# A change to a kernel

A Trainium2 kernel in raw Bass. Each change is traced through the code before it is run; then its result is given, and at the end why.

## The inputs

From the reference program:

~~~python
kernel_name = 'mk_lm_tower_d1_tok_ids1024_r4_af2e3e'
~~~

The reference program's inputs, by name, type and shape:

~~~text
x: int32 [16, 256]
L0_tok_w: float32 [50257, 256]
L0_attn_cos: float32 [512, 128]
L0_attn_sin: float32 [512, 128]
L0_attn_Wq: float32 [256, 1024]
L0_attn_Wk: float32 [256, 3072]
L0_attn_Wv: float32 [256, 3072]
L0_attn_Wb: float32 [256, 24]
L0_attn_Wa: float32 [256, 8]
L0_attn_A_log: float32 [8]
L0_attn_dt_bias: float32 [8]
L0_attn_conv_q: float32 [1024, 4]
L0_attn_conv_k: float32 [3072, 4]
L0_attn_conv_v: float32 [3072, 4]
L0_attn_Wg: float32 [256, 1024]
L0_attn_rms_weight: float32 [128]
L0_attn_Wo: float32 [1024, 256]
L0_ffn_router_w: float32 [8, 256]
L0_ffn_w1: float32 [8, 256, 1024]
L0_ffn_b1: float32 [8, 1024]
L0_ffn_w2: float32 [8, 1024, 256]
L0_ffn_b2: float32 [8, 256]
~~~

## The kernel

This version passes the check below. Parts that the changes do not touch are left out, as marked.

~~~python
from contextlib import ExitStack
import concourse.bass as bass
from concourse import mybir
ALU = mybir.AluOpType
ACT = mybir.ActivationFunctionType
F32 = mybir.dt.float32
BF16 = mybir.dt.bfloat16
I32 = mybir.dt.int32
AX_X = mybir.AxisListType.X
P = 128
B, T, D = 16, 256, 256
N = B * T
H, HD, NH, CS = 8, 128, 3, 4
KD_ = D // P
E, F = 8, 1024
CAP = -(-3 * N // (2 * E))
C = 32
NC_ = T // C
R = NH * C
CB = B * C
IT = H * NC_
LEVELS = 5
TT = 2 * NH + 1
QT = NH
GATE = TT
G_MIN = -104.0
# ... lines 27 to 35 stand in the diff
          rms_weight, wo, router_w, w1, b1, w2, b2, out):
    with ExitStack() as ctx:
        def sem(name):
            return ctx.enter_context(nc.semaphore(name))
        h_dram = nc.dram_tensor("h_dram", [N, D], F32, kind="Internal").ap()
        o_dram = nc.dram_tensor("o_dram", [H, P, B, T], F32, kind="Internal").ap()
        xe_dram = nc.dram_tensor("xe_dram", [TRASH + N, D], F32, kind="Internal").ap()
        ye_dram = nc.dram_tensor("ye_dram", [TRASH, D], F32, kind="Internal").ap()
        ident = ctx.enter_context(nc.sbuf_tensor("ident", [P, P], F32))
        with ExitStack() as attn:
# ... lines 46 to 49 left out
            t["glog"] = sb("glog", [C, (IT + 1) * B])
            t["beta"] = sb("beta", [R, IT * B])
            t["neg_eg"] = sb("neg_eg", [R, IT * B])
            t["keep"] = sb("keep", [P, IT + 1])
            t["start"] = sb("start", [P, IT + 1])
            t["tri"] = sb("tri", [C, C])
            t["suf3"] = sb("suf3", [C, P])
            t["ones"] = sb("ones", [P, P])
# ... lines 58 to 70 left out
def embed(nc, t, ident, x, w_tok, wb, wa, a_log, dt_bias, h_dram, xe_dram, sem):
    QN = 4
    QT_ = NT // QN
    with ExitStack() as ctx:
# ... lines 75 to 97 left out
        pg = ctx.enter_context(nc.psum_tensor("pg", [P, 2, 512], F32))
# ... lines 99 to 141 left out
        def _(pool):
            pool.wait_ge(s_ids, 16)
            for j in range(NT):
                pool.indirect_dma_start(rows[:, j, :], None, w_tok,
                                        bass.IndirectOffsetOnAxis(ap=ids[:, j:j + 1], axis=0)
                                        ).then_inc(s_rows[j // QT_], 16)
            cnt = [0]
            def step(ins):
                cnt[0] += 1
                ins.then_inc(s_cst, 1)
                pool.wait_ge(s_cst, cnt[0])
            def sel(ap, pattern, base, cm, op):
                step(pool.affine_select(out=ap, in_=ap, compare_op=op, fill=0.0, base=base,
# ... lines 155 to 181 left out
        def _(dve):
            done = [0]
            def step(ins):
                done[0] += 1
                ins.then_inc(s_v, 1)
# ... lines 187 to 198 left out
            for q in range(QN):
# ... lines 200 to 205 left out
                dve.tensor_scalar(stat[:, 2, qs], stat[:, 0, qs], 0.0, None, ALU.mult).then_inc(s_cent, 1)
                dve.wait_ge(s_sq, q + 1)
                dve.tensor_reduce(stat[:, 1, qs], sq[:, :, :], AX_X, ALU.add).then_inc(s_var, 1)
                dve.wait_ge(s_sd, q + 1)
                step(dve.reciprocal(stat[:, 3, qs], stat[:, 2, qs]))
                dve.tensor_tensor(xn[:, qs, :], xn[:, qs, :],
                                  stat[:, 3, qs].unsqueeze(2).to_broadcast([P, QT_, D]),
                                  ALU.mult).then_inc(s_xn, 1)
# ... lines 214 to 216 left out
            beta = t["beta"].rearrange("p (h m) -> p h m", h=H)
# ... lines 218 to 221 left out
            step(dve.tensor_tensor(s3[0], gt3[:, :, H * NH:].rearrange("p m h -> p h m"),
                                   dtb[:, :].unsqueeze(2).to_broadcast([C, H, P]), ALU.add))
            step(dve.tensor_scalar(soft[:, 1, :], soft[:, 0, :], -1.0, None, ALU.mult))
            dve.tensor_tensor(soft[:, 1, :], soft[:, 0, :], soft[:, 1, :], ALU.min).then_inc(s_gv, 1)
            dve.wait_ge(s_ga, 2)
            step(dve.tensor_scalar(soft[:, 3, :], soft[:, 2, :], 1.0, None, ALU.add))
            dve.tensor_scalar(soft[:, 4, :], soft[:, 3, :], -1.0, None, ALU.add).then_inc(s_gv, 1)
# ... lines 229 to 231 left out
            step(dve.reciprocal(soft[:, 2, :], soft[:, 3, :]))
            step(dve.tensor_tensor(soft[:, 4, :], soft[:, 4, :], soft[:, 2, :], ALU.mult))
            step(dve.tensor_tensor(soft[:, 4, :], soft[:, 4, :], soft[:, 1, :], ALU.add))
            step(dve.scalar_tensor_tensor(out=soft[:, 4, :], in0=soft[:, 0, :], scalar=0.0,
                                          in1=soft[:, 4, :], op0=ALU.max, op1=ALU.add))
            step(dve.tensor_scalar(expa[:, :], expa[:, :], -1.0, None, ALU.mult))
            step(dve.tensor_tensor(s3[4], s3[4], expa[:, :].unsqueeze(2).to_broadcast([C, H, P]),
                                   ALU.mult))
            dve.tensor_scalar(t["glog"][:, 0:n_gl], soft[:, 4, :], G_MIN, None, ALU.max).then_inc(s_gv, 1)
            dve.wait_ge(s_ga, 4)
            step(dve.tensor_scalar(t["beta"][:, :], t["beta"][:, :], 0.5, 0.5, ALU.mult, ALU.add))
            step(dve.reciprocal(t["beta"][:, :], t["beta"][:, :]))
            dve.wait_ge(s_eg, 2)
            step(dve.tensor_scalar(t["neg_eg"][:, :], t["neg_eg"][:, :], -1.0, None, ALU.mult))
            step(dve.memset(t["neg_eg"].rearrange("p (h m) -> p h m", h=H)[:, :, 0:B], 0.0))
# ... lines 247 to 252 left out
        def _(act):
# ... lines 254 to 258 left out
            for q in range(QN):
                qs = slice(q * QT_, (q + 1) * QT_)
# ... lines 261 to 271 left out
            act.activation(expa[:, :], alog[:, :], ACT.Exp).then_inc(s_ga, 1)
            act.wait_ge(s_gv, 1)
            act.activation(soft[:, 2, :], soft[:, 1, :], ACT.Exp).then_inc(s_ga, 1)
            act.wait_ge(s_ga, 2)
            act.activation(soft[:, 1, :], soft[:, 2, :], ACT.Ln, bias=one32[:, :]).then_inc(s_ga, 1)
            act.activation(t["beta"][:, :], t["beta"][:, :], ACT.Exp, scale=-1.0).then_inc(s_ga, 1)
            for m in range(2):
                act.wait_ge(s_g, NC_ + m + 1)
                act.activation(t["neg_eg"][:, m * 512:(m + 1) * 512], pg[0:R, m, :],
                               ACT.Exp).then_inc(s_eg, 1)
        @block.tensor
        def _(pe):
# ... lines 284 to 297 left out
            for c in range(NC_):
                if c >= 2:
                    pe.wait_ge(s_gc, c - 1)
                for k in range(KD_):
                    mm = pe.matmul(pg[0:C, c % 2, :], wab[:, k, :], t["xnT"][:, k, c, :],
                                   start=(k == 0), stop=(k == KD_ - 1))
                mm.then_inc(s_g, 1)
# ... lines 305 to 310 left out
def attention(nc, t, ident, wq, wk, wv, wg, conv_q, conv_k, conv_v, o_dram, sem):
    with ExitStack() as ctx:
        def sb(name, shape, dt=F32):
            return ctx.enter_context(nc.sbuf_tensor(name, shape, dt))
        w_h = sb("w_h", [P, KD_, TT + 1, P])
        cw = sb("cw", [P, TT, CS])
        raw = sb("raw", [P, TT, B, C + CS - 1])
        cv = sb("cv", [P, TT, B, C])
        kq = sb("kq", [P, B, NH + 1, C])
        vq = sb("vq", [P, B, NH, C])
        ksq = sb("ksq", [P, B, NH, C])
        qsq = sb("qsq", [P, CB])
        gtri = sb("gtri", [C, B, C])
        ed = sb("ed", [P, B, C])
        sdn = sb("sdn", [P, B])
        dt_ = sb("dt_", [R, B, NH + 1, C])
        up = sb("up", [P, B, NH + 1, C])
        u0 = sb("u0", [R, B, R])
# ... lines 329 to 332 left out
        state = sb("state", [P, B, HD])
        vs = sb("vs", [R, B, HD])
        kd = sb("kd", [R, B, HD])
        xs = sb("xs", [P, B, HD])
        gate_n = sb("gate_n", [P, CB])
        gate = sb("gate", [P, CB])
        osq = sb("osq", [P, CB])
        rt = sb("rt", [P, CB])
        og = sb("og", [P, CB])
        sm = sb("sm", [R, 6, B])
        sdec = sb("sdec", [P, B])
        tok = sb("tok", [C, 2, B])
        tok2 = sb("tok2", [C, B // 2, C])
        ps = lambda name, shape: ctx.enter_context(nc.psum_tensor(name, shape, F32))
        pj = ps("pj", [P, 2, 512])
        wa_ = ps("wa_", [P, 512])
        wb_ = ps("wb_", [P, 512])
        tb = ps("tb", [P, 2, 512])
        ta = ps("ta", [P, 2, 512])
        GW = [wa_, wb_]
        GT = [ta, tb]
        KKB = [wa_, wb_, tb[:, 0, :], tb[:, 1, :]]
# ... lines 355 to 366 stand in the diff
        NTOK = 4
        def lo_hi(ap3, lev, half):
            w = 1 << lev
            return ap3.rearrange("p b (m two w) -> p b m two w", two=2, w=w)[:, :, :, half, :]
        block = ctx.enter_context(nc.Block())
        @block.sync
        def _(sp):
            def load_head(h):
                for k in range(KD_):
                    rowsl = slice(k * P, (k + 1) * P)
                    for src, t0, n in ((wk, 0, NH), (wv, NH + 1, NH)):
                        v = src[rowsl, :].rearrange("p (i h c) -> p i h c", i=NH, h=H)
                        for i in range(NH):
                            sp.dma_start(w_h[:, k, t0 + i, :], v[:, i, bass.ds(h, 1), :].rearrange(
                                "p a c -> p (a c)")).then_inc(S["w"], 16)
                    for src, t0 in ((wq, QT), (wg, GATE)):
                        v = src[rowsl, :].rearrange("p (h c) -> p h c", h=H)
                        sp.dma_start(w_h[:, k, t0, :], v[:, bass.ds(h, 1), :].rearrange(
                            "p a c -> p (a c)")).then_inc(S["w"], 16)
                for src, t0, n in ((conv_k, 0, NH), (conv_q, QT, 1), (conv_v, NH + 1, NH)):
                    v = src.rearrange("(i h p) w -> p i h w", i=n, h=H)
# ... lines 388 to 397 stand in the diff
                    store(h, c, h * NC_ + c)
                load_head(h + 1)
                store(h, NC_ - 1, h * NC_ + NC_ - 1)
            with sp.Fori(0, NC_ - 1) as c:
# ... lines 402 to 408 stand in the diff
            def item(kind, a, base, k, it, chunk):
                bank = pj[:, k % 2, :]
                if not (it is None and k < 2):
                    pe.wait_ge(S["item_out"], base + k - 1)
# ... lines 413 to 420 stand in the diff
                        mm = pe.matmul(bank, w_h[:, h2, tile, :], chunk(h2),
                                       start=(h2 == 0), stop=(h2 == KD_ - 1))
                else:
                    src = kq if kind == "kn" else vq
                    for j in range(4):
# ... lines 426 to 431 stand in the diff
            with pe.Fori(0, IT) as it:
                base = it * NS + N0
                nxt = (it + 1) % NC_
                def chunk(h2):
                    return t["xnT"][:, h2, bass.ds(nxt, 1), :].rearrange("p a c -> p (a c)")
                todo = [(k, *s) for k, s in enumerate(STREAM)]
                def stream(n):
                    for _ in range(n):
                        k, kind, a = todo.pop(0)
                        if kind == "c" and a == 0:
                            pe.wait_ge(S["w"], wneed)
                        item(kind, a, base, k, it, chunk)
                wneed = ((it + 1) // NC_ + 1) * (16 * W_DMAS)
                pe.wait_ge(S["ksq"], it + 1)
                pe.wait_ge(S["state"], it * 4 + 1)
                for b in range(B):
# ... lines 448 to 466 stand in the diff
                                          yt[:, 8 * g + j, :], ident[0:R, 0:R])
                    mm.then_inc(S["z0t"], 1)
                stream(2)
                for lev in range(LEVELS):
                    last = lev == LEVELS - 1
                    for g in range(2):
# ... lines 473 to 476 left out
                        for j in range(8):
                            b = 8 * g + j
                            mm = pe.matmul(GW[g][0:R, j * R // 2:(j + 1) * R // 2], up[0:R, b, 0:NH, :],
                                           lo_hi(zt, lev, 0)[:, b], start=True, stop=True)
                        mm.then_inc(S["p2"], 1)
                    stream(N_AFTER[lev][0])
                    for g in range(2):
# ... lines 484 to 486 left out
                        for j in range(8):
# ... lines 488 to 492 left out
                            mm = pe.matmul(GW[g][0:R, j * R // 2:(j + 1) * R // 2], lhs, rhs,
                                           start=True, stop=True)
                        mm.then_inc(S["zn"], 1)
                    stream(N_AFTER[lev][1])
                    if not last:
                        for g in range(2):
                            pe.wait_ge(S["zadd"], 2 * LEVELS * it + 2 * lev + g + 1)
                            for j in range(8):
                                mm = pe.transpose(GT[g][0:R, j // 4, (j % 4) * P:(j % 4) * P + R],
                                                  zt[:, 8 * g + j, :], ident[0:R, 0:R])
                            mm.then_inc(S["ytt"], 1)
                assert not todo
                for g in range(4):
                    for j in range(4):
                        b = 4 * g + j
                        mm = pe.matmul(KSB[g][:, j * HD:(j + 1) * HD], kq[:, b, :, :],
                                       state[:, b, :], start=True, stop=True)
                    mm.then_inc(S["ks"], 1)
                for g in range(4):
# ... lines 512 to 518 left out
                    for j in range(4):
                        b = 4 * g + j
                        mm = pe.matmul(XB[g][0:R, j * HD:(j + 1) * HD], yt[:, b, :], vs[:, b, :],
                                       start=True, stop=True)
                    mm.then_inc(S["x"], 1)
                pe.wait_ge(S["qs"], 4 * (it + 1))
                pe.wait_ge(S["small"], NSM * (it + 1))
                for g in range(4):
                    pe.wait_ge(S["xo"], 4 * it + g + 1)
                    for j in range(4):
                        b = 4 * g + j
                        mm = pe.matmul(o_ps[:, b * C:(b + 1) * C], xs[:, b, :], up[:, b, NH, :],
                                       start=True, stop=True)
                mm.then_inc(S["o"], 1)
                for g in range(4):
                    for j in range(4):
                        b = 4 * g + j
                        mm = pe.matmul(SUB[g][:, j * HD:(j + 1) * HD], kd[:, b, :], xs[0:R, b, :],
                                       start=True, stop=True)
                    mm.then_inc(S["su"], 1)
                pe.wait_ge(S["oqs"], it + 1)
                pe.matmul(rms_ps, t["one_d"][:, :], osq[:, :], start=True, stop=True).then_inc(S["rms"], 1)
        @block.scalar
        def _(act):
            def item(kind, a, base, k, it):
                bank = pj[:, k % 2, :]
                nxt = 0 if it is None else it + 1
                act.wait_ge(S["item"], base + k + 1)
                if kind == "d":
                    if it is not None:
                        act.wait_ge(S["dt"], it + 1)
# ... lines 550 to 557 stand in the diff
                    act.copy(raw[:, a, :, CS - 1:], bank)
# ... lines 559 to 569 stand in the diff
                else:
                    for j in range(4):
                        b = 4 * a + j
                        ins = act.mul(vs[:, b, :], bank[0:R, j * HD:(j + 1) * HD], sm[:, 4, b:b + 1])
                ins.then_inc(S["item_out"], 1)
            def silu(tile, it):
                nxt = 0 if it is None else it + 1
# ... lines 577 to 582 stand in the diff
                silu(tile, None)
            with act.Fori(0, IT) as it:
                base = it * NS + N0
                todo = [(k, *s) for k, s in enumerate(STREAM)]
                def stream(n):
# ... lines 588 to 597 stand in the diff
                    act.wait_ge(S["z0t"], 2 * it + g + 1)
                    act.copy(zt[:, 8 * g:8 * g + 8, :],
                             GT[g][0:R, :, :].rearrange("p k (j r) -> p (k j) r", r=P)[:, :, 0:R]
                             ).then_inc(S["z0"], 1)
                stream(2)
                for lev in range(LEVELS):
                    stream(N_AFTER[lev][0])
                    stream(N_AFTER[lev][1])
# ... lines 606 to 619 left out
                act.wait_ge(S["qsq"], 2 * it + 1)
                for tile in range(NH):
                    silu(tile, it)
                act.wait_ge(S["o"], it + 1)
                act.activation(osq[:, :], o_ps, ACT.Square).then_inc(S["osq"], 1)
                for tile in range(NH, TT):
                    silu(tile, it)
                act.wait_ge(S["rms"], it + 1)
                act.activation(rt[:, :], rms_ps, ACT.Sqrt, bias=t["eps_rms"][:, :]).then_inc(S["rt"], 1)
        @block.vector
        def _(dve):
            def halo(keep, n):
                dve.tensor_scalar(raw[:, :, :, 0:CS - 1].rearrange("p t b w -> p (t b) w"),
                                  raw[:, :, :, C:].rearrange("p t b w -> p (t b) w"),
                                  keep, None, ALU.mult).then_inc(S["halo"], 1)
            def conv(tile, it):
                base = 0 if it is None else it * NS + N0
                k = (FIRST if it is None else STREAM).index(("c", tile))
                nxt = 0 if it is None else it + 1
                dve.wait_ge(S["item_out"], base + k + 1)
                for i in range(CS - 2, -1, -1):
                    n = nxt * NCV + (CS - 1) * tile + (CS - 2 - i)
                    if i < CS - 2:
                        dve.wait_ge(S["conv"], n)
# ... lines 644 to 674 stand in the diff
                    for j in range(4):
                        b = 4 * g + j
                        ins = dve.scalar_tensor_tensor(
                            out=up[0:R, b, :, :], in0=KKB[g][0:R, j * P:(j + 1) * P].rearrange(
# ... lines 679 to 684 stand in the diff
                    dve.wait_ge(S["u0"], 2 * it + g + 1)
                    dve.tensor_reduce(tok[:, 0, bs], u0[0:C, bs, C:2 * C], AX_X, ALU.add).then_inc(S["tok"], 1)
                    dve.tensor_reduce(tok[:, 1, bs], u0[C:2 * C, bs, 2 * C:], AX_X, ALU.add
                                      ).then_inc(S["tok"], 1)
                    dve.wait_ge(S["tok"], nt + 2)
                    dve.tensor_tensor(tok[:, 0, bs], tok[:, 0, bs], tok[:, 1, bs], ALU.mult
                                      ).then_inc(S["tok"], 1)
                    dve.wait_ge(S["tok"], nt + 3)
                    dve.tensor_tensor(tok2[:, :, :], tok[:, 0, bs].unsqueeze(2).to_broadcast([C, 8, C]),
                                      ident[0:C, 0:C].unsqueeze(1).to_broadcast([C, 8, C]), ALU.mult
                                      ).then_inc(S["tok"], 1)
                    dve.wait_ge(S["tok"], nt + 4)
                    dve.wait_ge(S["yi"], 2 * it + g + 1)
                    dve.tensor_tensor(yt[0:C, bs, 2 * C:], yt[0:C, bs, 2 * C:], tok2[:, :, :],
                                      ALU.add).then_inc(S["y0"], 1)
                conv(0, it)
                conv(1, it)
                for lev in range(LEVELS):
                    last = lev == LEVELS - 1
                    for g in range(2):
# ... lines 705 to 708 left out
                        if last:
                            w = C // 2
                            dve.tensor_tensor(
                                lo_hi(p2l, lev, 0)[:, 8 * g:8 * g + 8],
                                src.rearrange("p j (m w) -> p j m w", w=w),
                                mask.rearrange("p j (m w) -> p j m w", w=w), ALU.mult).then_inc(S["p2m"], 1)
                        else:
                            dve.tensor_tensor(p2[:, 8 * g:8 * g + 8, :], src, mask,
                                              ALU.mult).then_inc(S["p2m"], 1)
                    if lev == 0:
                        conv(2, it)
                    for g in range(2):
# ... lines 721 to 724 left out
                        dst = dst[:, 8 * g:8 * g + 8]
                        dve.tensor_tensor(
                            dst, GW[g][0:R, 0:4 * R].rearrange("p (j m w) -> p j m w", j=8, w=w), dst,
                            ALU.add).then_inc(S["zadd"], 1)
                    if lev < 4:
                        conv(lev + 3, it)
# ... lines 731 to 743 stand in the diff
                        b = 4 * g + j
                        ins = dve.scalar_tensor_tensor(
# ... lines 746 to 755 stand in the diff
                g = t["glog"][:, 0:B] if it is None else t["glog"][:, bass.ds((it + 1) * B, B)]
                pool.tensor_tensor(gtri[:, :, :], g.unsqueeze(2).to_broadcast([C, B, C]),
                                   t["tri"][:, :].unsqueeze(1).to_broadcast([C, B, C]),
                                   ALU.mult).then_inc(S["gtri"], 1)
            def make_dt(base, it):
                k = (FIRST if it is None else STREAM).index(("d", 0))
                pool.wait_ge(S["item_out"], base + k + 1)
                if it is not None:
                    pool.wait_ge(S["up"], 4 * (it + 1))
# ... lines 765 to 787 stand in the diff
                    pool.wait_ge(S["up"], 4 * it + 2 * g + 2)
# ... lines 789 to 809 stand in the diff
    GT_ = G * P
    with ExitStack() as ctx:
        def sb(name, shape, dt=F32):
            return ctx.enter_context(nc.sbuf_tensor(name, shape, dt))
        wo_s = sb("wo_s", [P, H, D])
        rw = sb("rw", [P, 1])
# ... lines 816 to 839 left out
        pr = [ctx.enter_context(nc.psum_tensor(f"pr{u}", [P, G, D], F32)) for u in range(2)]
        tp = ctx.enter_context(nc.psum_tensor("tp", [P, KD_, 512], F32))
        lp = ctx.enter_context(nc.psum_tensor("lp", [P, 512], F32))
        cp = ctx.enter_context(nc.psum_tensor("cp", [P, 512], F32))
# ... lines 844 to 846 left out
        s_c, s_ws, s_pr, s_hs, s_keep, s_v = (sem("c_" + n) for n in ("c", "ws", "pr", "hs", "keep", "v"))
# ... lines 848 to 860 left out
        def _(sp):
            sp.dma_start(wo_s[:, :, :], wo.rearrange("(h p) n -> p h n", h=H)).then_inc(s_w, 16)
            sp.dma_start(rw[:, :], rms_weight.unsqueeze(1)).then_inc(s_w, 16)
            def load(g, u):
                for hh in range(H):
                    src = o_dram[hh].rearrange("p (g b) t -> p g (b t)", b=GT_ // T)
                    sp.dma_start(o_in[:, u, hh, :], src[:, bass.ds(g, 1), :].rearrange(
                        "p a c -> p (a c)")).then_inc(s_in[u], 16)
                sp.dma_start(h_in[:, u, :, :], h_v[bass.ds(g, 1)].rearrange(
# ... lines 870 to 880 left out
        def _(pool):
            n = [0]
            def step(ins):
                n[0] += 1
                ins.then_inc(s_c, 1)
                pool.wait_ge(s_c, n[0])
            step(pool.memset(trif[:, :], 1.0))
            step(pool.affine_select(out=trif[:, :], in_=trif[:, :], compare_op=ALU.is_ge, fill=0.0, base=0,
                                    pattern=[[1, P]], channel_multiplier=-1))
            step(pool.iota(rank[:, :], [[-1, E]], base=E, channel_multiplier=0,
                           allow_small_or_imprecise_dtypes=True))
            step(pool.iota(ebase[:, :], [[CAP, E]], base=0, channel_multiplier=0,
                           allow_small_or_imprecise_dtypes=True))
            step(pool.iota(trash[:, :], [[P, NT]], base=TRASH, channel_multiplier=1,
                           allow_small_or_imprecise_dtypes=True))
            def body(g, u, more):
                pool.wait_ge(s_hs, g + 3)
                pool.sem_inc(s_passed, 1)
                pool.tensor_copy(k["h2"][:, bass.ds(g * G, G), :], hs[:, :, :]).then_inc(s_keep, 1)
                pool.wait_ge(s_slot, g + 1)
                pool.sem_inc(s_passed, 1)
                for j in range(G):
                    pool.indirect_dma_start(xe_dram, bass.IndirectOffsetOnAxis(ap=slot[:, u, j:j + 1], axis=0),
                                            xc[:, u, j, :], None).then_inc(s_scat, 16)
                pool.wait_ge(s_scat, g * (16 * G) + 16 * G)
                pool.sem_inc(s_sent, 1)
            groups(pool, body)
        @block.tensor
        def _(pe):
            def project(g, u):
                pe.wait_ge(s_in[u], GROUP_IN * (g // 2 + 1))
                pe.wait_ge(s_hs, g + 1)
                for j in range(G):
                    for hh in range(H):
                        mm = pe.matmul(pr[u][:, j, :], o_in[:, u, hh, j * P:(j + 1) * P], wo_s[:, hh, :],
                                       start=(hh == 0), stop=(hh == H - 1))
                mm.then_inc(s_pr, 1)
# ... lines 918 to 922 left out
            def body(g, u, more):
# ... lines 924 to 926 left out
                for kk in range(KD_):
                    for j in range(G):
                        mm = pe.transpose(tp[:, kk, j * P:(j + 1) * P], xc[:, u, j, kk * P:(kk + 1) * P],
                                          ident[:, :])
                mm.then_inc(s_tr, 1)
                pe.wait_ge(s_xt, g + 1)
                for j in range(G):
                    for kk in range(KD_):
                        mm = pe.matmul(lp[:, j * E:(j + 1) * E], xT[:, kk, j * P:(j + 1) * P], rt_w[:, kk, :],
                                       start=(kk == 0), stop=(kk == KD_ - 1))
                mm.then_inc(s_lg, 1)
# ... lines 938 to 942 left out
                for i in range(G):
                    mm = pe.matmul(cp[:, G * E:(G + 1) * E], onesb[:, :], ohb[:, i, :],
                                   start=(i == 0), stop=(i == G - 1))
                mm.then_inc(s_pos, 1)
            groups(pe, body)
        @block.scalar
        def _(act):
            act.wait_ge(s_w, 32)
            for hh in range(H):
                ins = act.mul(wo_s[:, hh, :], wo_s[:, hh, :], rw[:, 0:1])
            ins.then_inc(s_ws, 1)
            act.wait_ge(s_ws, 2)
            def body(g, u, more):
# ... lines 956 to 963 left out
                act.activation(ex[:, :, :], lg[:, :, :], ACT.Exp).then_inc(s_ex, 1)
            groups(act, body)
        @block.vector
        def _(dve):
            dve.sem_inc(s_hs, 2)
            dve.sem_inc(s_keep, 1)
            dve.sem_inc(s_sent, 2)
# ... lines 971 to 981 left out
            def body(g, u, more):
                m = [0]
                def step(ins):
                    m[0] += 1
                    ins.then_inc(s_v, 1)
# ... lines 987 to 990 left out
                dve.tensor_tensor(hs[:, :, :], pr[u][:, :, :], h_in[:, u, :, :], ALU.add).then_inc(s_hs, 1)
# ... lines 992 to 995 left out
                dve.tensor_tensor(xc[:, u, :, :], hs[:, :, :], bc(st[:, 0, :], D), ALU.add).then_inc(s_cen, 1)
                dve.wait_ge(s_sq, g + 1)
                dve.tensor_reduce(st[:, 1, :], sq[:, :, :], AX_X, ALU.add).then_inc(s_var, 1)
                dve.wait_ge(s_sd, g + 1)
                step(dve.reciprocal(st[:, 3, :], st[:, 2, :]))
                dve.tensor_tensor(xc[:, u, :, :], xc[:, u, :, :], bc(st[:, 3, :], D), ALU.mult).then_inc(s_xn, 1)
# ... lines 1002 to 1032 left out
                dve.tensor_tensor(slot[:, u, :], sc[:, 5, :], tr, ALU.add).then_inc(s_slot, 1)
                assert m[0] == NV, m[0]
            groups(dve, body)
def experts(nc, ident, w1, b1, w2, b2, xe_dram, ye_dram, sem):
    JT = CAP // P
    FT = F // P
    HALF = CAP // 2
    with ExitStack() as ctx:
# ... lines 1041 to 1051 left out
        tp = ctx.enter_context(nc.psum_tensor("d_tp", [P, 2, 512], F32))
        hp = ctx.enter_context(nc.psum_tensor("hp", [P, 4, 512], F32))
# ... lines 1054 to 1083 left out
        def _(pe):
            pe.wait_ge(s_one, 1)
            with pe.Fori(0, E // 2) as i:
                for u in range(2):
                    e = i * 2 + u
                    pe.wait_ge(s_in[u], i * NL + NL)
                    for q in range(NTR):
                        pe.wait_ge(s_xt, e * NTR + (q + 1))
                        for j4 in range(4):
                            kk, j = divmod(4 * q + j4, JT)
                            mm = pe.transpose(tp[:, q % 2, j4 * P:(j4 + 1) * P],
                                              xe[:, u, j, kk * P:(kk + 1) * P], ident[:, :])
                        mm.then_inc(s_tr, 1)
                    pe.wait_ge(s_xt, e * NTR + (NTR + 2))
                    for f in range(FT):
                        for half in range(2):
                            q = 2 * f + half
                            pe.wait_ge(s_g, e * NH2 + (q + 1))
                            for kk in range(KD_):
                                mm = pe.matmul(hp[:, q % 4, 0:HALF], w1s[:, u, kk, f * P:(f + 1) * P],
                                               xT[:, kk, half * HALF:(half + 1) * HALF],
                                               start=(kk == 0), stop=(kk == KD_ - 1))
                            mm.then_inc(s_h, 1)
# ... lines 1107 to 1115 left out
        def _(act):
            act.sem_inc(s_g, 4)
# ... lines 1118 to 1131 left out
        def _(dve):
            dve.memset(one[:, :], 1.0).then_inc(s_one, 1)
            dve.sem_inc(s_xt, 2)
            dve.sem_inc(s_ye, 2)
            for u in range(2):
                dve.sem_inc(s_out[u], 16)
# ... lines 1138 to 1148 left out
def combine(nc, k, ye_dram, out, sem):
    Q = 4
    QN = NT // Q
    with ExitStack() as ctx:
# ... lines 1153 to 1164 left out
        def _(dve):
            for q in range(Q):
                qs = slice(q * QN, (q + 1) * QN)
                dve.wait_ge(s_y[q], 16 * QN)
                dve.tensor_tensor(yr[:, qs, :], yr[:, qs, :],
                                  k["weight"][:, qs].unsqueeze(2).to_broadcast([P, QN, D]),
                                  ALU.mult).then_inc(s_m, 1)
                dve.wait_ge(s_m, q + 1)
                dve.tensor_tensor(yr[:, qs, :], yr[:, qs, :], k["h2"][:, qs, :], ALU.add).then_inc(s_a, 1)
# ... lines 1174 to 1198 left out
~~~

## The check

Each version is built for the chip and then run in the instruction-level simulator with its race detector on. The run must end, and the outputs must be finite and agree with the reference within bounds. A version can fail by a data race, a semaphore race, a deadlock, NaN or inf, wrong values, a read of memory that it has not written, or a refusal by the build. The simulator fills memory that was never written with NaN and refuses most reads of bytes that still belong to an earlier tile.

## Change 1, to the kernel above

~~~diff
--- before.py
+++ after.py
@@ -27,9 +27,9 @@
 LN_EPS, L2_EPS, RMS_EPS = 1e-5, 1e-6, 1e-5
 NT = N // P
 TRASH = E * CAP
-STREAM = [("c", 0), ("c", 1), ("d", 0), ("s", 0), ("kn", 0), ("c", 2), ("kn", 1), ("c", 3), ("kn", 2),
+STREAM = [("d", 0), ("c", 0), ("c", 1), ("c", 2), ("kn", 0), ("kn", 1), ("c", 3), ("kn", 2),
           ("kn", 3), ("c", 4), ("vn", 0), ("c", 5), ("vn", 1), ("c", 6), ("vn", 2), ("vn", 3), ("g", 0)]
-FIRST = [s for s in STREAM if s[0] in "dscg"]
+FIRST = [s for s in STREAM if s[0] in "dcg"]
 N0, NS = len(FIRST), len(STREAM)
 N_AFTER = [(1, 1), (1, 1), (1, 1), (1, 1), (1, 0)]
 def build(nc, x, w_tok, wq, wk, wv, wb, wa, a_log, dt_bias, conv_q, conv_k, conv_v, wg,
@@ -355,12 +355,12 @@
         KSB = [tb[:, 0, :], tb[:, 1, :], ta[:, 0, :], ta[:, 1, :]]
         XB = [wa_, wb_, tb[:, 0, :], tb[:, 1, :]]
         SUB = [ta[:, 1, :], wa_, wb_, tb[:, 0, :]]
-        o_ps, rms_ps, n_ps = ta[:, 0, :], tb[:, 1, :], ta[:, 1, :]
+        o_ps, rms_ps, n_ps, s_ps = ta[:, 0, :], tb[:, 1, :], ta[:, 1, :], ta[:, 1, B:2 * B]
         S = {n: sem("m_" + n) for n in (
             "w", "item", "item_out", "norm", "kkp", "z0t", "qs", "tok", "p2", "zn", "ytt", "ks", "x",
             "o", "su", "rms", "small", "up", "y0", "p2m", "zadd", "r", "state", "halo", "conv", "rr",
             "t1", "sn", "z0", "y", "xo", "silu", "osq", "oqs", "rt", "gtri", "dt", "ksq", "qsq",
-            "gate", "u0", "yi", "og", "stored", "passed")}
+            "gate", "dsum", "sdn", "u0", "yi", "og", "stored", "passed")}
         W_DMAS = 2 * 8 + 3
         NSM = 7
         NCV = (CS - 1) * TT
@@ -388,10 +388,10 @@
                     sp.dma_start(cw[:, t0:t0 + n, :], v[:, :, bass.ds(h, 1), :].rearrange(
                         "p i a w -> p i (a w)"), allow_slow_non_contiguous=True).then_inc(S["w"], 16)
             def store(h, c, it):
-                sp.wait_ge(S["og"], it + 1)
+                sp.wait_ge(S["og"], it + 2)
                 sp.dma_start(o_dram[bass.ds(h, 1), :, :, bass.ds(c * C, C)].rearrange("a p b t -> (a p) b t"),
                              og[:, :].rearrange("p (b t) -> p b t", b=B)).then_inc(S["stored"], 16)
-            sp.sem_inc(S["stored"], 16)
+            sp.sem_inc(S["stored"], 32)
             load_head(0)
             with sp.Fori(0, H - 1) as h:
                 with sp.Fori(0, NC_ - 1) as c:
@@ -402,7 +402,7 @@
                 store(H - 1, c, (H - 1) * NC_ + c)
             load_head(0)
             store(H - 1, NC_ - 1, IT - 1)
-            sp.wait_ge(S["stored"], 16 * (IT + 1))
+            sp.wait_ge(S["stored"], 16 * (IT + 2))
             sp.wait_ge(S["w"], 16 * W_DMAS * (H + 1))
         @block.tensor
         def _(pe):
@@ -413,8 +413,6 @@
                 if kind == "d":
                     pe.wait_ge(S["gtri"], 1 if it is None else it + 2)
                     mm = pe.matmul(bank, t["suf3"][:, :], gtri[:, :, :], start=True, stop=True)
-                elif kind == "s":
-                    mm = pe.matmul(bank[:, 0:B], t["ones"][0:C, :], gtri[:, :, C - 1], start=True, stop=True)
                 elif kind in "cg":
                     tile = a if kind == "c" else GATE
                     for h2 in range(KD_):
@@ -426,6 +424,11 @@
                         mm = pe.transpose(bank[0:R, j * HD:(j + 1) * HD],
                                           src[:, 4 * a + j, 0:NH, :], ident[:, :])
                 mm.then_inc(S["item"], 1)
+            def sum_chunk(nxt):
+                pe.wait_ge(S["gtri"], nxt + 1)
+                pe.matmul(s_ps, t["ones"][0:C, :], gtri[:, :, C - 1], start=True, stop=True
+                          ).then_inc(S["dsum"], 1)
+            sum_chunk(0)
             pe.wait_ge(S["w"], 16 * W_DMAS)
             for k, (kind, a) in enumerate(FIRST):
                 item(kind, a, 0, k, None, lambda h2: t["xnT"][:, h2, 0, :])
@@ -448,19 +451,24 @@
                     mm = pe.matmul(n_ps[0:R, b:b + 1], ksq[:, b, :, :], t["ones"][:, 0:1],
                                    start=True, stop=True)
                 mm.then_inc(S["norm"], 1)
+                sum_chunk(it + 1)
                 pe.wait_ge(S["silu"], (it + 1) * TT)
                 for g in range(4):
                     if g == 3:
                         pe.wait_ge(S["sn"], it + 1)
+                    else:
+                        pe.wait_ge(S["state"], it * 4 + 2 + g)
                     for j in range(4):
                         b = 4 * g + j
                         mm = pe.matmul(KKB[g][0:R, j * P:(j + 1) * P], kq[:, b, 0:NH, :],
                                        kq[:, b, :, :], start=True, stop=True)
                     mm.then_inc(S["kkp"], 1)
-                stream(6)
+                stream(5)
                 for g in range(2):
                     if g == 1:
                         stream(1)
+                    if g == 0:
+                        pe.wait_ge(S["sdn"], it + 2)
                     pe.wait_ge(S["y0"], 2 * it + g + 1)
                     for j in range(8):
                         mm = pe.transpose(GT[g][0:R, j // 4, (j % 4) * P:(j % 4) * P + R],
@@ -550,8 +558,6 @@
                         act.wait_ge(S["small"], NSM * (it + 1))
                     bias = t["start"][:, 0:1] if it is None else t["start"][:, bass.ds(nxt, 1)]
                     ins = act.activation(ed[:, :, :], bank, ACT.Exp, bias=bias)
-                elif kind == "s":
-                    ins = act.activation(sdn[:, :], bank[:, 0:B], ACT.Exp)
                 elif kind == "c":
                     if a == 0:
                         act.wait_ge(S["halo"], 1 if it is None else it + 2)
@@ -559,11 +565,11 @@
                     ins = act.mul(cv[:, a, :, :], bank, cw[:, a, CS - 1:CS])
                 elif kind == "g":
                     if it is not None:
-                        act.wait_ge(S["gate"], it + 1)
+                        act.wait_ge(S["gate"], it + 2)
                     ins = act.activation(gate_n[:, :], bank, ACT.Silu)
                 elif kind == "kn":
                     if a == 0:
-                        act.wait_ge(S["small"], NSM * it + 4)
+                        act.wait_ge(S["small"], NSM * (it + 1))
                     for j in range(4):
                         b = 4 * a + j
                         ins = act.mul(kd[:, b, :], bank[0:R, j * HD:(j + 1) * HD], sm[:, 3, b:b + 1])
@@ -577,6 +583,10 @@
                 act.wait_ge(S["conv"], nxt * NCV + (CS - 1) * (tile + 1))
                 dst = kq[:, :, tile, :] if tile <= QT else vq[:, :, tile - QT - 1, :]
                 act.activation(dst, cv[:, tile, :, :], ACT.Silu).then_inc(S["silu"], 1)
+            def chunk_decay(nxt):
+                act.wait_ge(S["dsum"], nxt + 1)
+                act.activation(sdn[:, :], s_ps, ACT.Exp).then_inc(S["sdn"], 1)
+            chunk_decay(0)
             for k, (kind, a) in enumerate(FIRST):
                 item(kind, a, 0, k, None)
             for tile in range(TT):
@@ -588,10 +598,11 @@
                     for _ in range(n):
                         k, kind, a = todo.pop(0)
                         item(kind, a, base, k, it)
-                act.wait_ge(S["small"], NSM * it + 1)
+                act.wait_ge(S["small"], NSM * it + 4)
                 act.activation(sm[:, 4, :], sm[:, 0, :], ACT.Sqrt).then_inc(S["sn"], 1)
                 act.wait_ge(S["sn"], it + 1)
-                stream(6)
+                chunk_decay(it + 1)
+                stream(5)
                 for g in range(2):
                     if g == 1:
                         stream(1)
@@ -644,31 +655,45 @@
                     dve.scalar_tensor_tensor(out=cv[:, tile, :, :], in0=raw[:, tile, :, i:i + C],
                                              scalar=cw[:, tile, i:i + 1], in1=cv[:, tile, :, :],
                                              op0=ALU.mult, op1=ALU.add).then_inc(S["conv"], 1)
+            def scale_outputs(n):
+                dve.wait_ge(S["rt"], n + 1)
+                dve.reciprocal(rt[:, :], rt[:, :]).then_inc(S["rr"], 1)
+                dve.wait_ge(S["rr"], n + 1)
+                dve.tensor_tensor(rt[:, :], o_ps, rt[:, :], ALU.mult).then_inc(S["t1"], 1)
+            def make_ksq(nxt):
+                dve.wait_ge(S["silu"], nxt * TT + NH)
+                dve.tensor_tensor(ksq[:, :, :, :], kq[:, :, 0:NH, :], kq[:, :, 0:NH, :],
+                                  ALU.mult).then_inc(S["ksq"], 1)
             dve.memset(p2l[:, :, :], 0.0)
-            dve.memset(state[:, :, :], 0.0).then_inc(S["state"], 1)
+            dve.memset(o_ps, 0.0)
+            dve.memset(rt[:, :], 1.0).then_inc(S["rt"], 1)
+            dve.memset(state[:, :, :], 0.0).then_inc(S["state"], 4)
             dve.memset(raw[:, :, :, 0:CS - 1], 0.0).then_inc(S["halo"], 1)
             dve.wait_ge(S["w"], 16 * W_DMAS)
             for tile in range(TT):
                 conv(tile, None)
+            make_ksq(0)
             with dve.Fori(0, IT) as it:
                 base = it * NSM
                 cols = bass.ds(it * B, B)
                 dve.wait_ge(S["conv"], NCV * (it + 1))
                 halo(t["keep"][:, bass.ds(it + 1, 1)], it)
-                dve.wait_ge(S["norm"], it + 1)
-                dve.tensor_scalar(sm[:, 0, :], n_ps[0:R, 0:B], L2_EPS, None, ALU.add).then_inc(S["small"], 1)
-                dve.wait_ge(S["small"], base + 1)
-                dve.reciprocal(sm[:, 1, :], sm[:, 0, :]).then_inc(S["small"], 1)
-                dve.wait_ge(S["small"], base + 2)
-                dve.tensor_tensor(sm[:, 2, :], sm[:, 1, :], t["beta"][:, cols], ALU.mult).then_inc(S["small"], 1)
-                dve.wait_ge(S["small"], base + 3)
-                dve.tensor_tensor(sm[:, 3, :], sm[:, 2, :], ed[0:R, :, C - 1], ALU.mult).then_inc(S["small"], 1)
-                dve.tensor_copy(sm[:, 5, :], t["neg_eg"][:, cols]).then_inc(S["small"], 1)
-                dve.tensor_scalar(sdec[:, :], sdn[:, :], t["keep"][:, bass.ds(it, 1)], None, ALU.mult
-                                  ).then_inc(S["small"], 1)
                 dve.tensor_tensor(up[R:, :, NH, :], ed[R:, :, :],
                                   ident[R:, R:].unsqueeze(1).to_broadcast([C, B, C]),
                                   ALU.mult).then_inc(S["small"], 1)
+                dve.tensor_copy(sm[:, 5, :], t["neg_eg"][:, cols]).then_inc(S["small"], 1)
+                dve.wait_ge(S["state"], 4 * (it + 1))
+                dve.wait_ge(S["sdn"], it + 1)
+                dve.tensor_scalar(sdec[:, :], sdn[:, :], t["keep"][:, bass.ds(it, 1)], None, ALU.mult
+                                  ).then_inc(S["small"], 1)
+                dve.wait_ge(S["norm"], it + 1)
+                dve.tensor_scalar(sm[:, 0, :], n_ps[0:R, 0:B], L2_EPS, None, ALU.add).then_inc(S["small"], 1)
+                dve.wait_ge(S["small"], base + 4)
+                dve.reciprocal(sm[:, 1, :], sm[:, 0, :]).then_inc(S["small"], 1)
+                dve.wait_ge(S["small"], base + 5)
+                dve.tensor_tensor(sm[:, 2, :], sm[:, 1, :], t["beta"][:, cols], ALU.mult).then_inc(S["small"], 1)
+                dve.wait_ge(S["small"], base + 6)
+                dve.tensor_tensor(sm[:, 3, :], sm[:, 2, :], ed[0:R, :, C - 1], ALU.mult).then_inc(S["small"], 1)
                 dve.wait_ge(S["dt"], it + 1)
                 for g in range(4):
                     dve.wait_ge(S["kkp"], 4 * it + g + 1)
@@ -679,6 +704,7 @@
                                 "p (i c) -> p i c", c=C),
                             scalar=sm[:, 2, b:b + 1], in1=dt_[:, b, :, :], op0=ALU.mult, op1=ALU.mult)
                     ins.then_inc(S["up"], 1)
+                scale_outputs(it)
                 for g in range(2):
                     bs = slice(8 * g, 8 * g + 8)
                     nt = NTOK * (2 * it + g)
@@ -731,13 +757,14 @@
                 for g in range(4):
                     dve.wait_ge(S["ks"], 4 * it + g + 1)
                     if g == 0:
-                        dve.wait_ge(S["item_out"], it * NS + N0 + NS - 2)
+                        dve.wait_ge(S["item_out"], it * NS + N0 + NS - 1)
                     for j in range(4):
                         b = 4 * g + j
                         ins = dve.scalar_tensor_tensor(
                             out=vs[:, b, :], in0=KSB[g][0:R, j * HD:(j + 1) * HD],
                             scalar=sm[:, 5, b:b + 1], in1=vs[:, b, :], op0=ALU.mult, op1=ALU.add)
                     ins.then_inc(S["r"], 1)
+                make_ksq(it + 1)
                 for g in range(4):
                     dve.wait_ge(S["su"], 4 * it + g + 1)
                     for j in range(4):
@@ -746,10 +773,7 @@
                             out=state[:, b, :], in0=state[:, b, :], scalar=sdec[:, b:b + 1],
                             in1=SUB[g][:, j * HD:(j + 1) * HD], op0=ALU.mult, op1=ALU.add)
                     ins.then_inc(S["state"], 1)
-                dve.wait_ge(S["rt"], it + 1)
-                dve.reciprocal(rt[:, :], rt[:, :]).then_inc(S["rr"], 1)
-                dve.wait_ge(S["rr"], it + 1)
-                dve.tensor_tensor(rt[:, :], o_ps, rt[:, :], ALU.mult).then_inc(S["t1"], 1)
+            scale_outputs(IT)
         @block.gpsimd
         def _(pool):
             def make_gtri(it):
@@ -765,23 +789,17 @@
                 pool.tensor_tensor(dt_[:, :, :, :], ed[0:R, :, :].unsqueeze(2).to_broadcast([R, B, NH + 1, C]),
                                    t["dmask"][:, :, :].unsqueeze(1).to_broadcast([R, B, NH + 1, C]),
                                    ALU.mult).then_inc(S["dt"], 1)
-            def make_ksq(nxt):
-                pool.wait_ge(S["silu"], nxt * TT + NH)
-                pool.tensor_tensor(ksq[:, :, :, :], kq[:, :, 0:NH, :], kq[:, :, 0:NH, :],
-                                   ALU.mult).then_inc(S["ksq"], 1)
+            def gate_outputs(n):
+                pool.wait_ge(S["stored"], 16 * (n + 1))
+                pool.wait_ge(S["t1"], n + 1)
+                pool.tensor_tensor(og[:, :], rt[:, :], gate[:, :], ALU.mult).then_inc(S["og"], 1)
             make_gtri(None)
             make_dt(0, None)
-            make_ksq(0)
+            pool.memset(gate[:, :], 0.0).then_inc(S["gate"], 1)
             with pool.Fori(0, IT) as it:
                 base = it * NS + N0
-                pool.wait_ge(S["silu"], (it + 1) * TT)
-                pool.wait_ge(S["norm"], it + 1)
-                pool.tensor_tensor(qsq[:, :].rearrange("p (b c) -> p b c", c=C), kq[:, :, QT, :], kq[:, :, QT, :],
-                                   ALU.mult).then_inc(S["qsq"], 1)
-                pool.wait_ge(S["qsq"], 2 * it + 1)
-                pool.sem_inc(S["passed"], 1)
-                pool.tensor_scalar(qsq[:, :], qsq[:, :], RMS_EPS * HD * HD, None, ALU.mult
-                                   ).then_inc(S["qsq"], 1)
+                pool.wait_ge(S["item"], it * NS + 1)
+                pool.wait_ge(S["dsum"], it + 1)
                 make_gtri(it)
                 for g in range(2):
                     bs = slice(8 * g, 8 * g + 8)
@@ -789,21 +807,27 @@
                     pool.tensor_tensor(u0[:, bs, :], up[0:R, bs, 0:NH, :].rearrange("p b i c -> p b (i c)"),
                                        t["mask0"][:, :].unsqueeze(1).to_broadcast([R, 8, R]),
                                        ALU.mult).then_inc(S["u0"], 1)
-                pool.wait_ge(S["stored"], 16 * (it + 1))
-                pool.sem_inc(S["passed"], 1)
-                pool.tensor_copy(gate[:, :], gate_n[:, :]).then_inc(S["gate"], 1)
-                for g in range(2):
-                    bs = slice(8 * g, 8 * g + 8)
                     pool.wait_ge(S["u0"], 2 * it + g + 1)
                     pool.tensor_tensor(yt[:, bs, :], u0[:, bs, :],
                                        ident[0:R, 0:R].unsqueeze(1).to_broadcast([R, 8, R]),
                                        ALU.add).then_inc(S["yi"], 1)
+                pool.wait_ge(S["gate"], it + 1)
+                gate_outputs(it)
+                pool.wait_ge(S["og"], it + 1)
+                pool.sem_inc(S["passed"], 1)
+                pool.tensor_copy(gate[:, :], gate_n[:, :]).then_inc(S["gate"], 1)
+                pool.tensor_tensor(qsq[:, :].rearrange("p (b c) -> p b c", c=C), kq[:, :, QT, :], kq[:, :, QT, :],
+                                   ALU.mult).then_inc(S["qsq"], 1)
+                pool.wait_ge(S["qsq"], 2 * it + 1)
+                pool.sem_inc(S["passed"], 1)
+                pool.tensor_scalar(qsq[:, :], qsq[:, :], RMS_EPS * HD * HD, None, ALU.mult
+                                   ).then_inc(S["qsq"], 1)
                 make_dt(base, it)
-                make_ksq(it + 1)
                 pool.wait_ge(S["osq"], it + 1)
+                pool.wait_ge(S["qsq"], 2 * (it + 1))
                 pool.tensor_tensor(osq[:, :], osq[:, :], qsq[:, :], ALU.add).then_inc(S["oqs"], 1)
-                pool.wait_ge(S["t1"], it + 1)
-                pool.tensor_tensor(og[:, :], rt[:, :], gate[:, :], ALU.mult).then_inc(S["og"], 1)
+            pool.wait_ge(S["gate"], IT + 1)
+            gate_outputs(IT)
 def project_and_route(nc, k, ident, wo, rms_weight, router_w, h_dram, o_dram, xe_dram, sem):
     G = 4
     NG = NT // G
~~~

### Trace

1. Hunks in order.
 - STREAM loses ("s",0) and starts with ("d",0). FIRST, N0 and NS follow.
 - `s_ps = ta[:, 1, B:2 * B]` is new, beside `n_ps` in `ta[:, 1, :]`. Semaphores `dsum` and `sdn` are new.
 - The store waits `og` at it+2. `stored` is seeded with 32 and ends at 16*(IT+2).
 - PE: `sum_chunk`, waits on `state` for KKB, `stream(5)`, a wait on `sdn`.
 - ACT: `chunk_decay`, `gate` at it+2, `small` thresholds.
 - DVE: `scale_outputs`, `make_ksq`, memsets of `o_ps` and `rt`, `state` seeded by 4, the small ops reordered, the `item_out` threshold.
 - Pool: `gate_outputs` one trip late, `qsq` moved down, `make_gtri` with new waits.

2. Stream counts. The new STREAM has 8+9 = 17 entries. FIRST is d, c0..c6, g = 9, so N0=9 and NS=17. The trip streams 5+1+2+(4*2+1) = 17, so `assert not todo` holds. vn3 has index 15, so its count is base+16 = base+NS-1, which is the new DVE threshold.

3. Does the odd N0 and NS break the `pj` pair? FIRST's g has k=8, bank 0. The loop's d has k=0, bank 0 too, and waits only `item_out` >= base-1 = 8, which does not cover g (9). Before `stream(5)`, though, PE waits `silu` >= (it+1)*TT = 7. ACT issues those silus after item g, and its queue is strict FIFO by the Trainium skill's PSUM page. At it=1, g has k=16, bank 0, and the wait is silu >= 14, again issued after g. At it=IT-1 the form is the same. For k=1, bank 1, the wait is item_out >= base. The bank reuse is ordered.

4. gtri. Trip it overwrites the data for chunk it. Its d reader is count 1 at it=0 and (it-1)*17+10 later. The wait `item` >= it*17+1 is 1, 18, 35 against 1, 10, 27. `dsum` >= it+1 covers the other reader. `sum_chunk(it+1)` and the d item need gtri >= it+2, which this trip gives. The last index is IT, and glog has (IT + 1) * B columns.

5. sdn. ACT writes chunk it+1 after `sn`, whose producer waited small >= 7*it+4. The third small increment is the sdec read of sdn, and DVE itself waited sdn >= it+1. Both directions close.

6. State seed 4. At it=1 the norm wait is state >= 5, so SUB[0] = ta[:,1] has been read. KKB g=0,1,2 wait 6, 7, 8, matching SUB[1..3] = wa_, wb_, tb0. At it=0 the seed satisfies 1..4. KKB[3] = tb1 waits `sn`, an ACT instruction after the read of rms_ps.

7. Late outputs. `gate_outputs(0)` multiplies a zeroed gate by rt (o_ps is 0, rt is 1), and no store takes it: store(0) needs og >= 2, from n=1. The stored waits are 16, 32, 48 for n=0,1,2. The seed 32 admits the first two, and n=2 needs store(0) landed. At n=IT the wait is 16*(IT+1), and the final wait is 16*(IT+2), after IT stores. The gate copy waits og >= it+1. ACT's g waits gate >= it+2, that copy's count. The old `rt` is read before ACT rewrites it, because that write needs rms, then oqs, issued on Pool after `gate_outputs(it)`.

8. Is `o_ps` (ta0) overwritten before the late read? The first writer in the trip is the GT[0] transpose, which waits `y0` >= 2*it+1. DVE increments that after `scale_outputs(it)`.

9. Pool lost its `silu` and `norm` waits. Its reads of kq and gate_n now follow up >= 4*it+2, whose producers needed kkp, and PE issued kkp after silu >= (it+1)*7. g's ACT instruction precedes those silus. The qsq rewrite follows t1 >= it+1, downstream of the old oqs. These reads stay ordered.

10. DVE's early `up[R:, :, NH, :]` write: PE's old reader is the o matmul, before `su`, and DVE has waited su for all g. ed was written by d at k=0, below the item_out counts that conv waited on. `make_ksq(it+1)` overwrites ksq after norm >= it+1. It waits silus that depend on conv, qsq and the hidden ACT lines 606 to 619, with `r` already given. No cycle appears in the printed lines.

11. Bank ta[:,1] between norm and the transposes. PE issues 16 norm matmuls into columns 0:16, `mm.then_inc(S["norm"], 1)`, then `sum_chunk(it + 1)`. That writes columns 16:32 of the same 2 KiB bank on all 128 partitions. DVE, on norm >= it+1, issues `dve.tensor_scalar(sm[:, 0, :], n_ps[0:R, 0:B], ...)`, reading the same bank on partitions 0 to 95. Does anything order that read against the sum matmul? The only wait in sum_chunk is `S["gtri"]` >= it+2. At it=0 Pool gives it after item >= 1 and dsum >= 1, both met during FIRST, so it is already up when norm finishes. At it=1 Pool's make_gtri waits item >= 18 and dsum >= 2, neither tied to DVE's n_ps read of trip 1. The same holds at the last trip. `state`, `ksq` and `sn` do not stand between the two either: sn is waited only at KKB g=3, after the sum matmul.

12. Could the disjoint columns save it? The Trainium skill's PSUM page says a TensorE write and a VectorE access in one bank and quadrant collide even at disjoint columns, that the hardware does not arbitrate, and that guarding goes by bank and quadrant. Quadrants 0 to 2 are shared. Before the change the sum went to a `pj` bank, so this pair is new.

13. The neighbouring pairs in that bank: ACT's s_ps read follows small 4, hence after the n_ps read. The next transposes wait sdn >= it+2. For chunk 0, the norm matmuls wait ksq >= 1, thus silu >= 3, after `chunk_decay(0)`. Only the pair of step 11 is open.

14. Weighing: counts, parity, delayed outputs and waits close. What remains is the PE write of s_ps beside the DVE read of n_ps in ta[:,1], with no ordering in any trip. The likely first failure is a PSUM bank conflict reported as a race. The doubt is whether the detector judges by bank or by byte, since no bytes overlap and the values would otherwise come out right.

Verdict before the run: it fails with a data race (chance of passing: 35 in 100).

### Result

The version failed with a data race.

~~~text
PsumBankConflict: PSUM bank conflict (core 0): DVE READ(ta) and the earlier PE WRITE(ta) both use PSUM bank 7, partitions 0-31, and nothing orders them: the earlier instruction is PE instruction #117 and engine DVE is only synchronized with PE instructions through #116.
Prior Instruction I-800 :  PE Matmult wait:S[m_gtri]>=R[PE_tmp_797] out=[dt.float32@ta_set+528:[[1024, 128], [1, 16]]] in=[dt.float32@gtri_set+31:[[512, 32], [32, 16]], dt.float32@ones_set:[[128, 32], [1, 128]]] start_tensor_calc=True stop_tensor_calc=True tile_size=(32, 128) tile_position=(0, 0)  update:S[m_dsum]++1
Current Instruction I-1730 : DVE TensorScalarPtr wait:S[m_norm]>=R[DVE_tmp_1704] out=[dt.float32@sm_set:[[96, 96], [1, 16]]] in=[dt.float32@ta_set+512:[[1024, 96], [1, 16]], 0.000001] op0=AluOpType.add reverse0=False op1=AluOpType.bypass reverse1=False apply_transpose=False is_tensor_scalar_addr=False is_scalar_tensor_tensor=False is_tensor_tensor_scan=False negate_second_output=False  update:S[m_small]++1
~~~

## Trying a fix

Step 11 found this fault: PE #117, the `sum_chunk(it + 1)` matmul writing `ta` at offset 528, follows the `norm` increment. The DVE `tensor_scalar` that waits only for `norm` is therefore synchronized through #116, and its read of `n_ps` at offset 512 shares PSUM bank 7. A repair can put the sum before `norm`, yet after the `state` wait that frees `SUB[0]`.

~~~diff
--- before.py
+++ after.py
@@ -448,9 +448,9 @@
                 pe.wait_ge(S["ksq"], it + 1)
                 pe.wait_ge(S["state"], it * 4 + 1)
+                sum_chunk(it + 1)
                 for b in range(B):
                     mm = pe.matmul(n_ps[0:R, b:b + 1], ksq[:, b, :, :], t["ones"][:, 0:1],
                                    start=True, stop=True)
                 mm.then_inc(S["norm"], 1)
-                sum_chunk(it + 1)
                 pe.wait_ge(S["silu"], (it + 1) * TT)
                 for g in range(4):
~~~

Both PE writes to the bank now precede the `norm` increment, so the DVE read follows both. ACT reads `s_ps` after `small` 7*it+4 and `sn`, hence after that DVE read. The `gtri` count it+2 rests on `item` 17*it+1 and `dsum` it+1, both from earlier work, so no cycle appears. Each matmul starts its own group on disjoint columns. The main risk is a second race in the delayed outputs or in left-out lines. Chance of passing: 77 in 100.

The patched version passed the check.

The run confirms that the one moved line closes the reported pair and that no second fault appears; the patched version was not run on a chip. It cures the fault with no new wait. `norm` now comes behind the sum and its `gtri` wait. Another repair, not run, is a `small` wait (7*it+4) before the unmoved sum.

## Why change 1 failed

The deciding rule is on the Trainium skill's PSUM page: engines are kept apart by bank and quadrant, since disjoint columns still collide and the hardware does not arbitrate. Before the change, the `pj` bank of the sum was guarded by `item_out`. PE's matmuls complete in program order, by the same page, so the later `norm` covers the moved sum. A chip could be harmed too: if the two overlap in time it raises `PSUM_COLLISION`, and a colliding read mostly returns wrong data (not run).

The trace in hindsight. The forecast before the first run was right. Step 11 decided it, and steps 12 and 13 hold: they supply the bank rule and leave that one pair open. The stream total of 17, the `silu` thresholds 7 and 14, the `item` thresholds 1, 18, 35 and the `stored` waits 16, 32, 48 all recount. The result settles the doubt in step 14: the checker judges this pair by bank, not by byte. Step 10 touches the left-out ACT lines for its remark on cycles, and the pass of the patched version supports that remark for the simulator.

To carry over. When a result moves into spare columns of a PSUM bank that another engine accesses, check that every such access in a shared quadrant is ordered against the new matmul, because disjoint columns do not separate engines within a bank and quadrant. For example, the other engine waits for a semaphore raised by the matmul or a later matmul, or the matmul waits for the other engine's access.
